# A change to a kernel

A Trainium2 kernel in raw Bass. Each change is traced through the code before it is run; then its result is given, and at the end why.

## The inputs

From the reference program:

~~~python
kernel_name = 'mk_adj_resnorm_d1_adj_r2_ecdd06'
_drawn_inputs = setup_inputs
def setup_inputs(seed: int=0):
    np.random.seed(seed)
    _w = jnp.asarray
    def _rec_inputs():
        import jax
        import jax.numpy as jnp
        _gk = jax.random.key(seed)
        x = 7.22e-05 + 1 * jax.random.normal(jax.random.fold_in(_gk, 1), (4096, 512), jnp.float32)
        _w = (1.0 + jnp.arange(4096, dtype=jnp.float32)) ** (-0.5)
        _w = _w / _w.mean()
        _pij = jnp.clip(0.000488281 * _w[:, None] * _w[None, :], 0.0, 1.0)
        _a = jax.random.uniform(jax.random.fold_in(_gk, 2), (4096, 4096)) < _pij
        _af = _a.astype(jnp.float32)
        adj = _af
        return (x, adj)
    x, adj = _rec_inputs()
    def _L0_gnn_setup():
        import jax, jax.numpy as jnp
        import numpy as np
        N = 4096
        D = 512
        key = jax.random.key(seed)
        ks = jax.random.split(key, 13)
        w_scale = 1.0 / np.sqrt(D)
        inp = {'query': jax.random.normal(ks[0], (N, D), dtype=jnp.float32), 'key': jax.random.normal(ks[1], (N, D), dtype=jnp.float32), 'value': jax.random.normal(ks[2], (N, D), dtype=jnp.float32), 'adj_matrix': jax.random.randint(ks[3], (N, N), 0, 2).astype(jnp.float32), 'Wq': jax.random.normal(ks[4], (D, D), dtype=jnp.float32) * w_scale, 'bq': jax.random.normal(ks[5], (D,), dtype=jnp.float32) * 0.01, 'Wk': jax.random.normal(ks[6], (D, D), dtype=jnp.float32) * w_scale, 'bk': jax.random.normal(ks[7], (D,), dtype=jnp.float32) * 0.01, 'Wv': jax.random.normal(ks[8], (D, D), dtype=jnp.float32) * w_scale, 'bv': jax.random.normal(ks[9], (D,), dtype=jnp.float32) * 0.01, 'Wm': jax.random.normal(ks[10], (D, D), dtype=jnp.float32) * w_scale, 'bm': jax.random.normal(ks[11], (D,), dtype=jnp.float32) * 0.01}
        return inp
    _L0_gnn_all = _L0_gnn_setup()
    _L0_gnn_in = {k: v for k, v in _L0_gnn_all.items() if k in ('key', 'value', 'Wq', 'bq', 'Wk', 'bk', 'Wv', 'bv', 'Wm', 'bm')}
    del _L0_gnn_all
    return {'x': x, 'adj': adj, 'L0_gnn_key': _L0_gnn_in['key'], 'L0_gnn_value': _L0_gnn_in['value'], 'L0_gnn_Wq': _L0_gnn_in['Wq'], 'L0_gnn_bq': _L0_gnn_in['bq'], 'L0_gnn_Wk': _L0_gnn_in['Wk'], 'L0_gnn_bk': _L0_gnn_in['bk'], 'L0_gnn_Wv': _L0_gnn_in['Wv'], 'L0_gnn_bv': _L0_gnn_in['bv'], 'L0_gnn_Wm': _L0_gnn_in['Wm'], 'L0_gnn_bm': _L0_gnn_in['bm']}
def setup_inputs(seed=0):
    import zlib
    import numpy as np
    out = dict(_drawn_inputs(seed))
    spreads = {}
    factors = {'L0_gnn_bq': 61.364, 'L0_gnn_bk': 64.0, 'L0_gnn_bv': 6.99, 'L0_gnn_bm': 6.509}
    for name, (base, spread) in spreads.items():
        noise = np.random.default_rng([zlib.crc32(name.encode()), seed]).standard_normal(out[name].shape)
        drawn = base * np.exp(spread * noise) if base else spread * noise
        out[name] = jnp.asarray(drawn.astype(out[name].dtype))
    for name, factor in factors.items():
        out[name] = (out[name] * factor).astype(out[name].dtype)
    return out
~~~

## The kernel

This version passes the check below. Parts that the changes do not touch are left out, as marked.

~~~python
from contextlib import ExitStack, contextmanager
import concourse.bass as bass
from concourse import mybir
F32 = mybir.dt.float32
BF16 = mybir.dt.bfloat16
I32 = mybir.dt.int32
ALU = mybir.AluOpType
ACT = mybir.ActivationFunctionType
AX_X = mybir.AxisListType.X
P = 128
N = 4096
D = 512
DC = D // P
T = N // P
HT = T // 2
G8 = P // HT
GK = N // G8
CH = 3
SLOTS = CH * P
GS = SLOTS // G8
SPC = P // G8
MAXR = -(-GK // GS)
NB = N // 512
HALVES = 2 * T
KV = 3
INV_SCALE = 1.0 / float(N) ** 0.5
MASKED = -1e9
TINY = 1e-5
C_ID = 0
C_DESC = C_ID + P
C_GRP = C_DESC + GK
C_SEL = C_GRP + P
C_BK = C_SEL + HT
C_BA = C_BK + 1
C_THR = C_BA + T
C_NEG = C_THR + MAXR - 1
C_EPS = C_NEG + 1
C_B = C_EPS + 1
C_ALL = C_B + 3 * DC
@contextmanager
def strided(eng, start, stop, step):
    with eng.Fori(0, (stop - start) // step) as m:
        yield m * step + start
def build(nc, adj_tiles, adj_cols, kv_rows, value, x, xT, wq, wk, wv, wmT, bm, consts, out):
    with ExitStack() as ctx:
        def sb(name, shape, dt=F32):
            return ctx.enter_context(nc.sbuf_tensor(name, shape, dt))
        def sem(name):
            return ctx.enter_context(nc.semaphore(name))
        bank = [ctx.enter_context(nc.psum_tensor(f"bank{i}", [P, 512], F32)) for i in range(8)]
        cst = sb("cst", [P, C_ALL])
# ... lines 52 to 54 left out
        tile_select = cst[:, C_SEL:C_SEL + HT]
        qT = sb("qT", [P, DC, N])
        G = sb("G", [P, DC, D])
        beta = sb("beta", [P, D])
        vsum = sb("vsum", [P, D])
        ones = sb("ones", [P, P])
        left = sb("left", [P, 2, GK])
# ... lines 62 to 67 left out
        small = sb("small", [P, 64])
        rounds_i = sb("rounds_i", [1, 1], I32)
        O = sb("O", [P, T, D])
# ... lines 71 to 73 left out
        xT_buf = [o_flat[:, 10240 + i * 2048:10240 + (i + 1) * 2048].rearrange("p (d n) -> p d n", d=DC)
                  for i in range(2)]
        v_buf = [o_flat[:, 14336 + i * 1024:14336 + (i + 1) * 1024] for i in range(2)]
        kv = sb("kv", [P, KV, CH, 2 * D])
        kv_flat = kv[:, :, :, :].rearrange("p b c d -> p (b c d)")
        w_left = kv_flat[:, 0:2048].rearrange("p (e d) -> p e d", e=DC)
        w_right = kv_flat[:, 2048:4096].rearrange("p (e d) -> p e d", e=DC)
        beta_row = kv_flat[0:1, 4096:4096 + D]
        bm_row = kv_flat[0:1, 4608:4608 + D]
        adj_g = sb("adj_g", [P, KV, CH, P])
        keyT = sb("keyT", [P, CH, D])
        v_acc = keyT[:, 0:2, :].rearrange("p c d -> p (c d)")
        counted = keyT[:, 2, :]
        work = sb("work", [P, 2064])
        prodT = work[:, 0:2 * SLOTS].rearrange("p (b s) -> p b s", b=2)
        probT = work[:, 2 * SLOTS:4 * SLOTS].rearrange("p (b s) -> p b s", b=2)
        score = work[:, 4 * SLOTS:5 * SLOTS]
        M = work[:, 0:DC * D].rearrange("p (a d) -> p a d", a=DC)
        u_col = work[:, 2048:2052]
        w_col = work[:, 2052:2056]
# ... lines 94 to 103 left out
        spread = sb("spread", [P, CH, G8, SPC])
# ... lines 105 to 119 left out
        weights2_in = sem("weights2_in")
        bm_in = sem("bm_in")
        filled = sem("filled")
        prep_ps = sem("prep_ps")
        prep_sb = sem("prep_sb")
        adj_in = [sem(f"adj_in{i}") for i in range(4)]
        xT_in = [sem(f"xT_in{i}") for i in range(2)]
        v_in = [sem(f"v_in{i}") for i in range(2)]
        v_added = sem("v_added")
        joined_sb = sem("joined_sb")
        joined_used = sem("joined_used")
        q_ps = sem("q_ps")
        q_sb = sem("q_sb")
        c_ps = sem("c_ps")
        c_sb = sem("c_sb")
        left_sb = sem("left_sb")
        lead_sb = sem("lead_sb")
        lead_ps = sem("lead_ps")
        kv_zeroed = sem("kv_zeroed")
        rounds_ready = sem("rounds_ready")
        took = sem("took")
        spread_sb = sem("spread_sb")
        spread_ps = sem("spread_ps")
# ... lines 143 to 183 left out
        FILLS = 5
        TAKES = 4 * GS // 8
# ... lines 186 to 188 left out
        def one(ap, i):
            return ap[bass.ds(i, 1)].rearrange("a p n -> p (a n)")
        def cols(ap, start, n):
            return ap[:, bass.ds(start, n)]
        def wait_apart(eng, s, value):
            eng.wait_ge(s, value)
            eng.sem_inc(passed, 1)
# ... lines 196 to 204 left out
        def more_rounds(eng):
            eng.wait_ge(rounds_ready, 1)
            n = eng.value_load(rounds_i[0:1, 0:1], min_val=0, max_val=MAXR - 1)
            with eng.If(n > 0):
                with eng.Fori(0, n) as m:
                    yield m + 1
        IN_BUF = [len(range(b, T, KV)) for b in range(KV)]
        block = ctx.enter_context(nc.Block())
        @block.sync
        def _(sp):
            sp.dma_start(cst[:, :], consts).then_inc(cst_in, 16)
            sp.dma_start(w_left, wq.rearrange("(e p) d -> p e d", p=P)).then_inc(weights_in, 16)
            sp.dma_start(w_right, wk.rearrange("(e p) d -> p e d", p=P)).then_inc(weights_in, 16)
            sp.dma_start(bm_row, bm).then_inc(bm_in, 16)
            def load_values(b, i):
                sp.wait_ge(v_added, b + 1)
                sp.dma_start(v_buf[i], one(v_rows, b)).then_inc(v_in[i], 16)
            def load_xT(nb, j):
                sp.wait_ge(c_ps, nb + 1)
                sp.dma_start(xT_buf[j], xT[bass.ds(nb, 1)].rearrange("a p d n -> p (a d) n")
                             ).then_inc(xT_in[j], 16)
            def load_block(nb, values, before):
                for i in range(8):
                    sp.wait_ge(joined_sb, nb * 8 + (i + 1))
                    sp.dma_start(adj_buf[i % 4], one(adj_tiles, nb * 8 + i)).then_inc(adj_in[i % 4], 16)
                    if i == 1 and values:
                        for k in range(2):
                            load_values(nb * 2 + (2 + k), k)
                    if i == 3 and before is not None:
                        load_xT(nb - 1, before)
            for k in range(2):
                load_values(k, k)
            load_block(0, True, None)
            with strided(sp, 1, NB - 1, 2) as nb:
                for j in range(2):
                    load_block(nb + j, True, j)
            load_block(NB - 1, False, (NB - 2) % 2)
            load_xT(NB - 1, (NB - 1) % 2)
            sp.wait_ge(end_sb, 1)
            for i in range(4):
                sp.dma_start(x_buf[i], x_tiles[i]).then_inc(x_in[i], 16)
            def store(t, s):
                sp.wait_ge(fin_sb, t + 1)
                sp.dma_start(one(out_tiles, t), fin_buf[s % 2]).then_inc(stored[s % 2], 16)
            with strided(sp, 0, T - 4, 4) as t:
                for j in range(4):
                    store(t + j, j)
                    sp.dma_start(x_buf[j], one(x_tiles, t + (j + 4))).then_inc(x_in[j], 16)
            for t in range(T - 4, T):
                store(t, t)
            for i in range(2):
                sp.wait_ge(stored[i], 16 * (T // 2) + 16)
        @block.gpsimd
        def _(pool):
            nc.gpsimd.memset(v_acc, 0.0).then_inc(v_added, 2)
            def add_values(start, stop):
                with strided(pool, start, stop, 2) as b:
                    for j in range(2):
                        pool.wait_ge(v_in[j], b * 8 + 16)
                        pool.wait_ge(v_added, b + (j + 2))
                        nc.gpsimd.tensor_tensor(v_acc, v_acc, v_buf[j], ALU.add).then_inc(v_added, 1)
            add_values(0, 6)
            pool.wait_ge(prep_ps, 2 * DC + 5)
            pool.wait_ge(prep_sb, 2 * DC + 5)
            nc.gpsimd.memset(kv_flat, 0.0).then_inc(kv_zeroed, 1)
            add_values(6, 2 * NB)
            pool.wait_ge(kv_zeroed, 1)
            def gather(r, t, b, wait):
                n = r * T + t
                if wait:
                    wait_apart(pool, prodT_sb, n - (KV - 1))
                nc.gpsimd.tensor_copy(index_now[:, b, :], index[:, bass.ds(t, 1), :].rearrange("p a c -> p (a c)")
                                      ).then_inc(index_copied, 1)
                wait_apart(pool, index_copied, n + 1)
                for c in range(CH):
                    pool.indirect_dma_start(
                        adj_g[:, b, c, :], None, adj_cols,
                        bass.IndirectOffsetOnAxis(index_now[:, b, CH + c:CH + c + 1], 0),
                    ).then_inc(gathered[b], 16)
                if wait:
                    wait_apart(pool, pv_ps, n - (KV - 1))
                for c in range(CH):
                    pool.indirect_dma_start(
                        kv[:, b, c, :], None, kv_rows,
                        bass.IndirectOffsetOnAxis(index_now[:, b, c:c + 1], 0),
                        bounds_check=N - 1, oob_is_err=False,
                    ).then_inc(gathered[b], 16)
            def gather_round(r):
                wait_apart(pool, index_ready, r * (4 * CH) + 2 * CH)
                for t in range(KV + 2):
                    gather(r, t, t % KV, t >= KV)
                with strided(pool, KV + 2, HT - 2, KV) as t:
                    for j in range(KV):
                        gather(r, t + j, (KV + 2 + j) % KV, True)
                for t in range(HT - 2, HT + 1):
                    if t == HT:
                        wait_apart(pool, index_ready, r * (4 * CH) + 4 * CH)
                    gather(r, t, t % KV, True)
                with strided(pool, HT + 1, T, KV) as t:
                    for j in range(KV):
                        gather(r, t + j, (HT + 1 + j) % KV, True)
            gather_round(0)
            with more_rounds(pool) as r:
                gather_round(r)
            pool.wait_ge(end_sb, 1)
            with strided(pool, 0, T, 4) as t:
                for j in range(4):
                    pool.wait_ge(x_in[j], t * 4 + 16)
                    nc.gpsimd.tensor_tensor(x_buf[j], x_buf[j], beta[:, :], ALU.add).then_inc(xb_sb, 1)
        @block.tensor
        def _(pe):
# ... lines 316 to 319 left out
            pe.wait_ge(weights_in, 32)
            def scan(nb, h, i):
                wait_apart(pe, joined_sb, nb * 8 + (i + 5))
                for gg in range(G8 // 2):
                    m = i * (G8 // 2) + gg
                    at = (127 - m + h * (NB // 2) * DC * G8) - nb * (DC * G8)
                    mm = nc.tensor.matmul(bank[h][:, :], cols(one_hot, at, P),
                                          joined[i % 2][:, gg * GK:(gg + 1) * GK],
                                          start=False, stop=False, skip_group_check=True)
                mm.then_inc(joined_used, 1)
            for h in range(2):
                nc.tensor.matmul(bank[h][:, 0:P], one_hot[:, P:2 * P], one_hot[:, P:2 * P], start=True, stop=False,
                                 skip_group_check=True)
            for a in range(DC):
                for e in range(DC):
                    mm = nc.tensor.matmul(bank[4 + a][:, :], w_left[:, e, a * P:(a + 1) * P], w_right[:, e, :],
                                          start=(e == 0), stop=(e == DC - 1))
                mm.then_inc(prep_ps, 1)
                scan(0, 0, 2 * a)
                scan(0, 0, 2 * a + 1)
            bias = [cst[:, C_B + i * DC:C_B + (i + 1) * DC] for i in range(3)]
            for n, (w, b) in enumerate(((w_right, 0), (w_left, 1))):
                for a in range(DC):
                    for e in range(DC):
                        mm = nc.tensor.matmul(bank[2][:, n * DC + a:n * DC + a + 1], w[:, e, a * P:(a + 1) * P],
                                              bias[b][:, e:e + 1], start=(e == 0), stop=(e == DC - 1))
                mm.then_inc(prep_ps, 1)
            nc.tensor.matmul(bank[3][:, 0:DC], ones[:, :], small[:, 0:DC], start=True, stop=True
                             ).then_inc(prep_ps, 1)
            for a in range(DC):
                scan(1, 0, 2 * a)
                scan(1, 0, 2 * a + 1)
                if a == 0:
                    pe.wait_ge(weights2_in, 32)
                    pe.wait_ge(prep_sb, DC + 3)
                for e in range(DC):
                    mm = nc.tensor.matmul(bank[4 + a][:, :], w_left[:, e, a * P:(a + 1) * P], w_right[:, e, :],
                                          start=(e == 0), stop=(e == DC - 1))
                mm.then_inc(prep_ps, 1)
            for e in range(DC):
                mm = nc.tensor.matmul(bank[2][0:1, :], bias[2][:, e:e + 1], w_right[:, e, :],
                                      start=(e == 0), stop=(e == DC - 1))
            mm.then_inc(prep_ps, 1)
            pe.wait_ge(prep_sb, 2 * DC + 4)
            nc.tensor.matmul(bank[3][:, :], ones[0:1, :], beta_row, start=True, stop=True).then_inc(prep_ps, 1)
            pe.wait_ge(prep_sb, 2 * DC + 5)
            def project(nb, j, a):
                if a == 0:
                    pe.wait_ge(xT_in[j], nb * 8 + (16 - 8 * j))
                pe.wait_ge(q_sb, nb * DC + (a + 1))
                for d in range(DC):
                    mm = nc.tensor.matmul(bank[2 + a % 2][:, :], M[:, d, a * P:(a + 1) * P],
                                          xT_buf[j][:, d, :], start=(d == 0), stop=(d == DC - 1))
                mm.then_inc(q_ps, 1)
            def project_c(nb, j):
                pe.wait_ge(c_sb, nb + 1)
                for k in range(4):
                    for d in range(DC):
                        mm = nc.tensor.matmul(bank[4 + j][:, k:k + 1],
                                              xT_buf[j][:, d, k * P:(k + 1) * P], w_col[:, d:d + 1],
                                              start=(d == 0), stop=(d == DC - 1))
                mm.then_inc(c_ps, 1)
            def two_blocks(nb, h):
                for j in range(2):
                    for a in range(DC):
                        project(nb + (j - 2), j, a)
                        scan(nb + j, h, 2 * a)
                        scan(nb + j, h, 2 * a + 1)
                    project_c(nb + (j - 2), j)
            for nb in range(2, NB // 2, 2):
                two_blocks(nb, 0)
            with strided(pe, NB // 2, NB, 2) as nb:
                two_blocks(nb, 1)
            for a in range(DC):
                project(NB - 2, 0, a)
            project_c(NB - 2, 0)
            pe.wait_ge(v_added, 2 + 2 * NB)
            pe.wait_ge(lead_sb, 5)
            for k in range(2):
                mm = nc.tensor.matmul(bank[0][:, :], ones[:, :], v_acc[:, k * D:(k + 1) * D],
                                      start=(k == 0), stop=(k == 1))
            mm.then_inc(lead_ps, 1)
            nc.tensor.matmul(bank[1][0:1, 0:P], small[:, 42:43], ident, start=True, stop=True).then_inc(lead_ps, 1)
            def spread_slots(r, h):
                for c in range(CH):
                    pe.wait_ge(spread_sb, r * (2 * CH) + (h * CH + c + 1))
                    nc.tensor.matmul(bank[6 + h][:, c * HT:(c + 1) * HT],
                                     spread[:, c, :, :].rearrange("p g s -> p (g s)"), tile_select,
                                     start=True, stop=True).then_inc(spread_ps, 1)
            spread_slots(0, 0)
            for a in range(DC):
                project(NB - 1, 1, a)
            project_c(NB - 1, 1)
            pe.wait_ge(q_sb, NB * DC + 2)
            pe.wait_ge(c_sb, NB + 2)
            nc.tensor.transpose(bank[2][0:T, 0:P], c_cols[:, :], ident).then_inc(lead_ps, 1)
            spread_slots(0, 1)
            def attend(r):
                wait_apart(pe, index_ready, r * (4 * CH) + 4 * CH)
                def step(t, third, s, new, mid, old):
                    n, p = r * T + t, s % 2
                    def keys(c):
                        if not (s < 1 and c < 2):
                            pe.wait_ge(keyT_sb, n * CH + (c - 1))
                        ps = bank[4 + (s * CH + c) % 2]
                        for a in range(DC):
                            mm = nc.tensor.transpose(ps[:, a * P:(a + 1) * P], kv[:, s % KV, c, a * P:(a + 1) * P],
                                                     ident)
                        mm.then_inc(keyT_ps, 1)
                    def scores(c):
                        pe.wait_ge(keyT_sb, n * CH + (c + 1))
                        ps = bank[6 + p][:, c * P:(c + 1) * P]
                        for a in range(DC):
                            mm = nc.tensor.matmul(ps, keyT[:, c, a * P:(a + 1) * P], cols(qT[:, a, :], t * P, P),
                                                  start=False, stop=(a == DC - 1), skip_group_check=True)
                        return mm
                    def values(c):
                        return nc.tensor.matmul(bank[2 + p][:, :], probT[:, p, c * P:(c + 1) * P],
                                                kv[:, (s - 2) % KV, c, D:2 * D], start=(c == 0), stop=(c == CH - 1))
                    if old:
                        pe.wait_ge(probT_sb, n - 1)
                        if s >= 4:
                            pe.wait_ge(o_sb, n - 3)
                        for c in range(CH - 1):
                            values(c)
                    if mid:
                        pe.wait_ge(prodT_sb, n)
                        if s >= 2:
                            pe.wait_ge(masked, n - 1)
                        for c in range(CH):
                            mm = nc.tensor.transpose(bank[0][:, c * P:(c + 1) * P],
                                                     prodT[:, 1 - p, c * P:(c + 1) * P], ident)
                        mm.then_inc(prod_ps, 1)
                    if old:
                        values(CH - 1).then_inc(pv_ps, 1)
                    if new:
                        pe.wait_ge(gathered[s % KV], (r * IN_BUF[s % KV] + (third + 1)) * (32 * CH))
                        keys(0)
                        keys(1)
                    if new:
                        pe.wait_ge(c_ready, n + 1)
                        if s >= 2:
                            pe.wait_ge(prodT_sb, n - 1)
                        nc.tensor.matmul(bank[6 + p][:, 0:SLOTS], ones[:, :],
                                         c_diag[:, p, :].unsqueeze(1).broadcast_to([P, CH, P]),
                                         start=True, stop=False, skip_group_check=True)
                        scores(0)
                        keys(2)
                        scores(1)
                    if mid:
                        pe.wait_ge(weight_sb, n)
                        if s >= 2:
                            pe.wait_ge(probT_sb, n - 1)
                        for c in range(CH):
                            mm = nc.tensor.transpose(bank[1][:, c * P:(c + 1) * P], score[:, c * P:(c + 1) * P], ident)
                        mm.then_inc(probT_ps, 1)
                    if new:
                        scores(2).then_inc(score_ps, 1)
# ... lines 478 to 483 left out
            def out_step(t, s, new, old):
                if new:
# ... lines 486 to 488 left out
                    for a in range(DC):
                        mm = nc.tensor.transpose(bank[4 + s % 2][:, a * P:(a + 1) * P],
                                                 on_buf[s % 2][:, a * P:(a + 1) * P], ident)
                    mm.then_inc(onT_ps, 1)
                if old:
                    pe.wait_ge(onT_sb, t)
                    if s >= 3:
                        pe.wait_ge(y_sb, t - 2)
                    for a in range(DC):
                        mm = nc.tensor.matmul(bank[6 + s % 2][:, :], onT_buf[(s - 1) % 2][:, a, :], G[:, a, :],
                                              start=(a == 0), stop=(a == DC - 1))
                    mm.then_inc(y_ps, 1)
            for t in range(4):
                out_step(t, t, True, t >= 1)
            with strided(pe, 4, T, 4) as t:
                for j in range(4):
                    out_step(t + j, 4 + j, True, True)
            out_step(T, 4, False, True)
        @block.scalar
        def _(act):
            act.sem_inc(q_sb, 2)
            act.sem_inc(c_sb, 2)
            act.wait_ge(prep_ps, DC + 2)
            act.dma_start(w_left, wv.rearrange("(e p) d -> p e d", p=P)).then_inc(weights2_in, 16)
            act.dma_start(w_right, wmT.rearrange("(e p) d -> p e d", p=P)).then_inc(weights2_in, 16)
            act.wait_ge(prep_sb, DC + 3)
            with strided(act, 0, NB, 2) as nb:
                for j in range(2):
                    for a in range(DC):
                        act.wait_ge(q_ps, nb * DC + (DC * j + a + 1))
                        nc.scalar.activation(cols(qT[:, a, :], nb * 512 + 512 * j, 512), bank[2 + a % 2][:, :],
                                             ACT.Identity, bias=u_col[:, a:a + 1]).then_inc(q_sb, 1)
                    act.wait_ge(c_ps, nb + (j + 3))
                    nc.scalar.activation(cols(c_cols, nb * 4 + 4 * j, 4), bank[4 + j][:, 0:4],
                                         ACT.Identity, bias=kappa).then_inc(c_sb, 1)
            def attend(r, first):
                def size_of_scores(n):
                    act.wait_ge(prod_ps, n)
                    nc.scalar.activation(score, bank[0][:, 0:SLOTS], ACT.Abs).then_inc(abs_sb, 1)
                def step(t, third, s, new, mid, old):
                    n, p = r * T + t, s % 2
                    def copy_keys(c):
                        act.wait_ge(keyT_ps, n * CH + (c + 1))
                        if s >= 1:
                            act.wait_ge(score_ps, n)
                        nc.scalar.activation(keyT[:, c, :], bank[4 + (s * CH + c) % 2][:, :], ACT.Copy
                                             ).then_inc(keyT_sb, 1)
                    if mid:
                        size_of_scores(n)
                    if new:
                        copy_keys(0)
                        copy_keys(1)
                    if mid:
                        q = 1 - p
                        act.wait_ge(new_max_sb, n)
                        if not first:
                            nc.scalar.activation(alpha[:, q:q + 1], cols(neg_max, t - 1, 1), ACT.Exp,
                                                 bias=new_max[:, q:q + 1], scale=-1.0).then_inc(alpha_sb, 1)
                        nc.scalar.activation(p_rest[:, q:q + 1], cst[:, C_NEG:C_NEG + 1], ACT.Exp,
                                             bias=new_max[:, q:q + 1]).then_inc(exp_sb, 1)
                        nc.scalar.activation(score, score, ACT.Exp, bias=new_max[:, q:q + 1],
                                             accum_out=p_sum[:, q:q + 1]).then_inc(exp_sb, 1)
                    if new:
                        copy_keys(2)
                    if mid:
                        act.wait_ge(probT_ps, n)
                        if s >= 3:
                            act.wait_ge(pv_ps, n - 2)
                        nc.scalar.activation(probT[:, q, :], bank[1][:, 0:SLOTS], ACT.Copy).then_inc(probT_sb, 1)
                tile_steps(act, step)
            attend(0, True)
            with more_rounds(act) as r:
                attend(r, False)
            act.wait_ge(rest_sb, 1)
            nc.scalar.activation(p_all, neg_max[:, :], ACT.Exp, bias=cst[:, C_NEG:C_NEG + 1]).then_inc(end_exp, 1)
            def out_step(t, s, new, old):
                if new:
                    act.wait_ge(onT_ps, t + 1)
                    if s >= 2:
                        act.wait_ge(y_ps, t - 1)
                    nc.scalar.activation(onT_buf[s % 2].rearrange("p a r -> p (a r)"), bank[4 + s % 2][:, :], ACT.Copy
                                         ).then_inc(onT_sb, 1)
                if old:
                    act.wait_ge(mean_sb, t - 1)
                    nc.scalar.activation(std[:, s % 2:s % 2 + 1], mean_var[:, s % 2, 1:2], ACT.Sqrt,
                                         bias=cst[:, C_EPS:C_EPS + 1]).then_inc(std_sb, 1)
            for t in range(4):
                out_step(t, t, True, t >= 2)
# ... lines 577 to 582 left out
        def _(dve):
            dve.sem_inc(joined_sb, 4)
            dve.sem_inc(stored[0], 16)
            dve.sem_inc(stored[1], 16)
            nc.vector.memset(ones[:, :], 1.0).then_inc(filled, 1)
            nc.vector.memset(c_rows[:, :], 0.0).then_inc(filled, 1)
            nc.vector.memset(one_hot, 0.0).then_inc(filled, 1)
# ... lines 590 to 592 left out
            nc.vector.tensor_tensor(small[:, 0:DC], cst[:, C_B:C_B + DC], cst[:, C_B + DC:C_B + 2 * DC], ALU.mult
                                    ).then_inc(filled, 1)
            def join(k, i):
                dve.wait_ge(adj_in[i], (k - i) * 4 + 16)
                dve.wait_ge(joined_used, k + 1)
                nc.vector.tensor_scalar(joined[i % 2], adj_buf[i], 0.0, None, ALU.not_equal
                                        ).then_inc(joined_sb, 1)
            for a in range(DC):
                join(2 * a, 2 * a % 4)
                join(2 * a + 1, (2 * a + 1) % 4)
                dve.wait_ge(prep_ps, a + 1)
                nc.vector.tensor_scalar(M[:, a, :], bank[4 + a][:, :], INV_SCALE, None, ALU.mult).then_inc(prep_sb, 1)
            dve.wait_ge(prep_ps, DC + 2)
            nc.vector.tensor_scalar(u_col, bank[2][:, 0:DC], INV_SCALE, None, ALU.mult).then_inc(prep_sb, 1)
            nc.vector.tensor_scalar(w_col, bank[2][:, DC:2 * DC], INV_SCALE, None, ALU.mult).then_inc(prep_sb, 1)
            dve.wait_ge(prep_ps, DC + 3)
            nc.vector.tensor_scalar(small[:, 8:8 + DC], bank[3][:, 0:DC], INV_SCALE, 0.0, ALU.mult, ALU.add,
                                    accum_out=kappa).then_inc(prep_sb, 1)
            for a in range(DC):
                for k in (2 * a, 2 * a + 1):
                    join(8 + k, k % 4)
                dve.wait_ge(prep_ps, DC + 4 + a)
                nc.vector.tensor_copy(G[:, a, :], bank[4 + a][:, :]).then_inc(prep_sb, 1)
            dve.wait_ge(prep_ps, 2 * DC + 4)
            dve.wait_ge(bm_in, 16)
            nc.vector.tensor_tensor(beta_row, bank[2][0:1, :], bm_row, ALU.add).then_inc(prep_sb, 1)
            dve.wait_ge(prep_ps, 2 * DC + 5)
            nc.vector.tensor_copy(beta[:, :], bank[3][:, :]).then_inc(prep_sb, 1)
            with strided(dve, 16, HALVES, 4) as k:
                for i in range(4):
                    join(k + i, i)
            dve.wait_ge(joined_used, HALVES + 2)
            for h in range(2):
                nc.vector.scalar_tensor_tensor(left[:, h, :], bank[h][:, :], 0.0, descending, ALU.is_gt, ALU.mult
                                               ).then_inc(lead_sb, 1)
            for h in range(2):
                dve.wait_ge(lead_sb, 2 + h)
                nc.vector.tensor_scalar(counted, left[:, h, :], 0.0, 0.0, ALU.is_gt, ALU.add,
                                        accum_out=small[:, 40 + h:41 + h]).then_inc(lead_sb, 1)
            dve.wait_ge(lead_sb, 4)
            nc.vector.tensor_tensor(small[:, 42:43], small[:, 40:41], small[:, 41:42], ALU.max).then_inc(lead_sb, 1)
            def take(r, h):
                for i in range(0, GS, 8):
                    k = h * (TAKES // 2) + i // 4
                    if k:
                        wait_apart(dve, took, r * TAKES + k)
                    nc.vector.max(slots[:, h, i:i + 8], left[:, h, :]).then_inc(took, 1)
                    wait_apart(dve, took, r * TAKES + (k + 1))
                    nc.vector.match_replace(left[:, h, :], slots[:, h, i:i + 8], left[:, h, :], 0.0
                                            ).then_inc(took, 1)
                for c in range(CH):
                    nc.vector.tensor_tensor(spread[:, c, :, :], group_mask,
                                            slots[:, h, c * SPC:(c + 1) * SPC].unsqueeze(1)
                                            .broadcast_to([P, G8, SPC]), ALU.mult).then_inc(spread_sb, 1)
            def index_slots(r, h):
                dve.wait_ge(spread_ps, r * (2 * CH) + (h + 1) * CH)
                tiles = slice(h * HT, (h + 1) * HT)
                for c in range(CH):
                    v = bank[6 + h][:, c * HT:(c + 1) * HT]
                    nc.vector.tensor_scalar(index[:, tiles, c], v, -float(G8), cst[:, C_BK:C_BK + 1],
                                            ALU.mult, ALU.add).then_inc(index_ready, 1)
                    nc.vector.scalar_tensor_tensor(index[:, tiles, CH + c], v, -float(G8 * T),
                                                   cst[:, C_BA + h * HT:C_BA + (h + 1) * HT],
                                                   ALU.mult, ALU.add).then_inc(index_ready, 1)
            take(0, 0)
            dve.wait_ge(lead_ps, 1)
            nc.vector.tensor_copy(vsum[:, :], bank[0][:, :]).then_inc(lead_sb, 1)
            dve.wait_ge(lead_ps, 2)
            nc.vector.tensor_reduce(small[0:1, 43:44], bank[1][0:1, 0:P], AX_X, ALU.max).then_inc(lead_sb, 1)
            index_slots(0, 0)
            dve.wait_ge(lead_sb, 7)
            nc.vector.tensor_scalar(small[0:1, 44:44 + MAXR - 1], cst[0:1, C_THR:C_THR + MAXR - 1], small[0:1, 43:44],
                                    0.0, ALU.is_lt, ALU.add, accum_out=small[0:1, 60:61]).then_inc(lead_sb, 1)
            dve.wait_ge(lead_sb, 8)
            nc.vector.tensor_copy(rounds_i[:, :], small[0:1, 60:61]).then_inc(rounds_ready, 1)
            take(0, 1)
            dve.wait_ge(lead_ps, 3)
            nc.vector.tensor_copy(c_rows[0:T, :], bank[2][0:T, 0:P]).then_inc(lead_sb, 1)
            index_slots(0, 1)
            dve.wait_ge(lead_sb, 9)
            def attend(r, first):
                def step(t, third, s, new, mid, old):
                    n, p = r * T + t, s % 2
                    if new:
                        nc.vector.tensor_scalar(c_diag[:, p, :], c_rows[:, :], cols(ident, t, 1), None, ALU.mult
                                                ).then_inc(c_ready, 1)
                    if mid:
                        q = 1 - p
                        dve.wait_ge(prod_ps, n)
                        prod = bank[0][:, 0:SLOTS]
                        dve.wait_ge(abs_sb, n)
                        nc.vector.tensor_scalar(score, score, TINY, MASKED, ALU.is_lt, ALU.mult
                                                ).then_inc(tiny_sb, 1)
                        dve.wait_ge(tiny_sb, n)
                        nc.vector.tensor_tensor(score, score, prod, ALU.add).then_inc(masked, 1)
                        dve.wait_ge(masked, n)
                        nc.vector.tensor_reduce(chunk_max[:, q:q + 1], score, AX_X, ALU.max, negate=True
                                                ).then_inc(max_sb, 1)
                        dve.wait_ge(max_sb, n)
                        if first:
                            nc.vector.tensor_scalar(new_max[:, q:q + 1], chunk_max[:, q:q + 1], -MASKED, None,
                                                    ALU.min).then_inc(new_max_sb, 1)
                        else:
                            nc.vector.tensor_tensor(new_max[:, q:q + 1], chunk_max[:, q:q + 1],
                                                    cols(neg_max, t - 1, 1), ALU.min).then_inc(new_max_sb, 1)
                    if old:
                        dve.wait_ge(pv_ps, n - 1)
                        acc = O[:, bass.ds(t - 2, 1), :].rearrange("p a d -> p (a d)")
                        if first:
                            nc.vector.tensor_copy(acc, bank[2 + p][:, :]).then_inc(o_sb, 1)
                        else:
                            nc.vector.scalar_tensor_tensor(acc, acc, alpha[:, p:p + 1], bank[2 + p][:, :],
                                                           ALU.mult, ALU.add).then_inc(o_sb, 1)
                    if mid:
                        dve.wait_ge(exp_sb, n * 2)
                        nc.vector.tensor_scalar(score, score, p_rest[:, q:q + 1], None, ALU.subtract
                                                ).then_inc(weight_sb, 1)
                        l = cols(denom, t - 1, 1)
                        nc.vector.scalar_tensor_tensor(l if first else l_add[:, q:q + 1], p_rest[:, q:q + 1],
                                                       -float(SLOTS), p_sum[:, q:q + 1], ALU.mult, ALU.add
                                                       ).then_inc(denom_sb if first else sum_sb, 1)
                        if not first:
                            dve.wait_ge(alpha_sb, n - T)
                            dve.wait_ge(sum_sb, n - T)
                            nc.vector.scalar_tensor_tensor(l, l, alpha[:, q:q + 1], l_add[:, q:q + 1],
                                                           ALU.mult, ALU.add).then_inc(denom_sb, 1)
                        nc.vector.tensor_copy(cols(neg_max, t - 1, 1), new_max[:, q:q + 1]).then_inc(state_sb, 1)
                    if new:
                        dve.wait_ge(score_ps, n + 1)
                        nc.vector.tensor_tensor(prodT[:, p, :], bank[6 + p][:, 0:SLOTS],
                                                adj_g[:, s % KV, :, :].rearrange("p c r -> p (c r)"), ALU.mult
                                                ).then_inc(prodT_sb, 1)
                tile_steps(dve, step)
                dve.wait_ge(o_sb, r * T + T)
                dve.wait_ge(denom_sb, r * T + T)
                dve.wait_ge(state_sb, r * T + T)
# ... lines 729 to 804 left out
def kernel(x, adj, L0_gnn_key, L0_gnn_value, L0_gnn_Wq, L0_gnn_bq, L0_gnn_Wk, L0_gnn_bk, L0_gnn_Wv, L0_gnn_bv,
# ... lines 806 to 813 left out
    args = {n: nc.dram_tensor(n, a.shape, mybir.dt.from_np(a.dtype), kind="ExternalInput").ap()
            for n, a in arrays.items()}
    out = nc.dram_tensor("out", (N, D), F32, kind="ExternalOutput").ap()
# ... lines 817 to 820 left out
~~~

## The check

Each version is built for the chip and then run in the instruction-level simulator with its race detector on. The run must end, and the outputs must be finite and agree with the reference within bounds. A version can fail by a data race, a semaphore race, a deadlock, NaN or inf, wrong values, a read of memory that it has not written, or a refusal by the build. The simulator fills memory that was never written with NaN and refuses most reads of bytes that still belong to an earlier tile.

## Change 1, to the kernel above

~~~diff
--- before.py
+++ after.py
@@ -78,12 +78,15 @@
         kv_flat = kv[:, :, :, :].rearrange("p b c d -> p (b c d)")
         w_left = kv_flat[:, 0:2048].rearrange("p (e d) -> p e d", e=DC)
         w_right = kv_flat[:, 2048:4096].rearrange("p (e d) -> p e d", e=DC)
+        v_left = kv_flat[:, 5120:7168].rearrange("p (e d) -> p e d", e=DC)
+        m_right = kv_flat[:, 7168:9216].rearrange("p (e d) -> p e d", e=DC)
         beta_row = kv_flat[0:1, 4096:4096 + D]
         bm_row = kv_flat[0:1, 4608:4608 + D]
         adj_g = sb("adj_g", [P, KV, CH, P])
         keyT = sb("keyT", [P, CH, D])
         v_acc = keyT[:, 0:2, :].rearrange("p c d -> p (c d)")
         counted = keyT[:, 2, :]
+        c_part = keyT[:, 2, :]
         work = sb("work", [P, 2064])
         prodT = work[:, 0:2 * SLOTS].rearrange("p (b s) -> p b s", b=2)
         probT = work[:, 2 * SLOTS:4 * SLOTS].rearrange("p (b s) -> p b s", b=2)
@@ -130,6 +133,7 @@
         joined_used = sem("joined_used")
         q_ps = sem("q_ps")
         q_sb = sem("q_sb")
+        c_part_sb = sem("c_part_sb")
         c_ps = sem("c_ps")
         c_sb = sem("c_sb")
         left_sb = sem("left_sb")
@@ -223,23 +227,25 @@
                 sp.wait_ge(c_ps, nb + 1)
                 sp.dma_start(xT_buf[j], xT[bass.ds(nb, 1)].rearrange("a p d n -> p (a d) n")
                              ).then_inc(xT_in[j], 16)
-            def load_block(nb, values, before):
+            def load_block(nb, j, first=False, values=True):
                 for i in range(8):
                     sp.wait_ge(joined_sb, nb * 8 + (i + 1))
                     sp.dma_start(adj_buf[i % 4], one(adj_tiles, nb * 8 + i)).then_inc(adj_in[i % 4], 16)
                     if i == 1 and values:
                         for k in range(2):
                             load_values(nb * 2 + (2 + k), k)
-                    if i == 3 and before is not None:
-                        load_xT(nb - 1, before)
+                    if i == 3:
+                        load_xT(nb, j)
+                    if i == 5 and first:
+                        sp.dma_start(v_left, wv.rearrange("(e p) d -> p e d", p=P)).then_inc(weights2_in, 16)
+                        sp.dma_start(m_right, wmT.rearrange("(e p) d -> p e d", p=P)).then_inc(weights2_in, 16)
             for k in range(2):
                 load_values(k, k)
-            load_block(0, True, None)
+            load_block(0, 0, first=True)
             with strided(sp, 1, NB - 1, 2) as nb:
                 for j in range(2):
-                    load_block(nb + j, True, j)
-            load_block(NB - 1, False, (NB - 2) % 2)
-            load_xT(NB - 1, (NB - 1) % 2)
+                    load_block(nb + j, (1 + j) % 2)
+            load_block(NB - 1, (NB - 1) % 2, values=False)
             sp.wait_ge(end_sb, 1)
             for i in range(4):
                 sp.dma_start(x_buf[i], x_tiles[i]).then_inc(x_in[i], 16)
@@ -346,23 +352,6 @@
                 mm.then_inc(prep_ps, 1)
             nc.tensor.matmul(bank[3][:, 0:DC], ones[:, :], small[:, 0:DC], start=True, stop=True
                              ).then_inc(prep_ps, 1)
-            for a in range(DC):
-                scan(1, 0, 2 * a)
-                scan(1, 0, 2 * a + 1)
-                if a == 0:
-                    pe.wait_ge(weights2_in, 32)
-                    pe.wait_ge(prep_sb, DC + 3)
-                for e in range(DC):
-                    mm = nc.tensor.matmul(bank[4 + a][:, :], w_left[:, e, a * P:(a + 1) * P], w_right[:, e, :],
-                                          start=(e == 0), stop=(e == DC - 1))
-                mm.then_inc(prep_ps, 1)
-            for e in range(DC):
-                mm = nc.tensor.matmul(bank[2][0:1, :], bias[2][:, e:e + 1], w_right[:, e, :],
-                                      start=(e == 0), stop=(e == DC - 1))
-            mm.then_inc(prep_ps, 1)
-            pe.wait_ge(prep_sb, 2 * DC + 4)
-            nc.tensor.matmul(bank[3][:, :], ones[0:1, :], beta_row, start=True, stop=True).then_inc(prep_ps, 1)
-            pe.wait_ge(prep_sb, 2 * DC + 5)
             def project(nb, j, a):
                 if a == 0:
                     pe.wait_ge(xT_in[j], nb * 8 + (16 - 8 * j))
@@ -372,27 +361,53 @@
                                           xT_buf[j][:, d, :], start=(d == 0), stop=(d == DC - 1))
                 mm.then_inc(q_ps, 1)
             def project_c(nb, j):
+                pe.wait_ge(c_part_sb, nb * DC + DC)
                 pe.wait_ge(c_sb, nb + 1)
                 for k in range(4):
-                    for d in range(DC):
-                        mm = nc.tensor.matmul(bank[4 + j][:, k:k + 1],
-                                              xT_buf[j][:, d, k * P:(k + 1) * P], w_col[:, d:d + 1],
-                                              start=(d == 0), stop=(d == DC - 1))
+                    mm = nc.tensor.matmul(bank[4 + j][:, k:k + 1], c_part[:, k * P:(k + 1) * P], ones[:, 0:1],
+                                          start=True, stop=True)
                 mm.then_inc(c_ps, 1)
-            def two_blocks(nb, h):
+            for a in range(DC):
+                scan(1, 0, 2 * a)
+                scan(1, 0, 2 * a + 1)
+                if a == 0:
+                    pe.wait_ge(weights2_in, 32)
+                    pe.wait_ge(prep_sb, DC + 3)
+                for e in range(DC):
+                    mm = nc.tensor.matmul(bank[4 + a][:, :], v_left[:, e, a * P:(a + 1) * P], m_right[:, e, :],
+                                          start=(e == 0), stop=(e == DC - 1))
+                mm.then_inc(prep_ps, 1)
+                project(0, 0, a)
+            pe.wait_ge(prep_sb, 2 * DC + 3)
+            for e in range(DC):
+                mm = nc.tensor.matmul(bank[6][0:1, :], bias[2][:, e:e + 1], m_right[:, e, :],
+                                      start=(e == 0), stop=(e == DC - 1))
+            mm.then_inc(prep_ps, 1)
+            project_c(0, 0)
+            pe.wait_ge(prep_sb, 2 * DC + 4)
+            nc.tensor.matmul(bank[7][:, :], ones[0:1, :], beta_row, start=True, stop=True).then_inc(prep_ps, 1)
+            def block_step(nb, j, h):
+                for a in range(DC):
+                    project(nb - 1, 1 - j, a)
+                    scan(nb, h, 2 * a)
+                    scan(nb, h, 2 * a + 1)
+                project_c(nb - 1, 1 - j)
+            for nb in range(2, NB // 2):
+                block_step(nb, nb % 2, 0)
+            with strided(pe, NB // 2, NB, 2) as nb:
                 for j in range(2):
-                    for a in range(DC):
-                        project(nb + (j - 2), j, a)
-                        scan(nb + j, h, 2 * a)
-                        scan(nb + j, h, 2 * a + 1)
-                    project_c(nb + (j - 2), j)
-            for nb in range(2, NB // 2, 2):
-                two_blocks(nb, 0)
-            with strided(pe, NB // 2, NB, 2) as nb:
-                two_blocks(nb, 1)
+                    block_step(nb + j, j, 1)
+            def spread_slots(r, h):
+                for c in range(CH):
+                    pe.wait_ge(spread_sb, r * (2 * CH) + (h * CH + c + 1))
+                    nc.tensor.matmul(bank[6 + h][:, c * HT:(c + 1) * HT],
+                                     spread[:, c, :, :].rearrange("p g s -> p (g s)"), tile_select,
+                                     start=True, stop=True).then_inc(spread_ps, 1)
+            pe.wait_ge(prep_sb, 2 * DC + 5)
+            spread_slots(0, 0)
             for a in range(DC):
-                project(NB - 2, 0, a)
-            project_c(NB - 2, 0)
+                project(NB - 1, 1, a)
+            project_c(NB - 1, 1)
             pe.wait_ge(v_added, 2 + 2 * NB)
             pe.wait_ge(lead_sb, 5)
             for k in range(2):
@@ -400,16 +415,6 @@
                                       start=(k == 0), stop=(k == 1))
             mm.then_inc(lead_ps, 1)
             nc.tensor.matmul(bank[1][0:1, 0:P], small[:, 42:43], ident, start=True, stop=True).then_inc(lead_ps, 1)
-            def spread_slots(r, h):
-                for c in range(CH):
-                    pe.wait_ge(spread_sb, r * (2 * CH) + (h * CH + c + 1))
-                    nc.tensor.matmul(bank[6 + h][:, c * HT:(c + 1) * HT],
-                                     spread[:, c, :, :].rearrange("p g s -> p (g s)"), tile_select,
-                                     start=True, stop=True).then_inc(spread_ps, 1)
-            spread_slots(0, 0)
-            for a in range(DC):
-                project(NB - 1, 1, a)
-            project_c(NB - 1, 1)
             pe.wait_ge(q_sb, NB * DC + 2)
             pe.wait_ge(c_sb, NB + 2)
             nc.tensor.transpose(bank[2][0:T, 0:P], c_cols[:, :], ident).then_inc(lead_ps, 1)
@@ -508,9 +513,6 @@
         def _(act):
             act.sem_inc(q_sb, 2)
             act.sem_inc(c_sb, 2)
-            act.wait_ge(prep_ps, DC + 2)
-            act.dma_start(w_left, wv.rearrange("(e p) d -> p e d", p=P)).then_inc(weights2_in, 16)
-            act.dma_start(w_right, wmT.rearrange("(e p) d -> p e d", p=P)).then_inc(weights2_in, 16)
             act.wait_ge(prep_sb, DC + 3)
             with strided(act, 0, NB, 2) as nb:
                 for j in range(2):
@@ -597,6 +599,23 @@
                 dve.wait_ge(joined_used, k + 1)
                 nc.vector.tensor_scalar(joined[i % 2], adj_buf[i], 0.0, None, ALU.not_equal
                                         ).then_inc(joined_sb, 1)
+            def project_c(nb, j):
+                dve.wait_ge(xT_in[j], nb * 8 + (16 - 8 * j))
+                dve.wait_ge(prep_sb, DC + 3)
+                dve.wait_ge(c_ps, nb + 2)
+                for d in range(DC):
+                    if d == 0:
+                        nc.vector.tensor_scalar(c_part, xT_buf[j][:, d, :], w_col[:, d:d + 1], None, ALU.mult
+                                                ).then_inc(c_part_sb, 1)
+                    else:
+                        dve.wait_ge(c_part_sb, nb * DC + d)
+                        nc.vector.scalar_tensor_tensor(c_part, xT_buf[j][:, d, :], w_col[:, d:d + 1], c_part,
+                                                       ALU.mult, ALU.add).then_inc(c_part_sb, 1)
+            def join_block(nb, j):
+                for i in range(8):
+                    join(nb * 8 + i, i % 4)
+                    if i == 4:
+                        project_c(nb - 1, 1 - j)
             for a in range(DC):
                 join(2 * a, 2 * a % 4)
                 join(2 * a + 1, (2 * a + 1) % 4)
@@ -608,29 +627,30 @@
             dve.wait_ge(prep_ps, DC + 3)
             nc.vector.tensor_scalar(small[:, 8:8 + DC], bank[3][:, 0:DC], INV_SCALE, 0.0, ALU.mult, ALU.add,
                                     accum_out=kappa).then_inc(prep_sb, 1)
+            join(8, 0)
+            join(9, 1)
             for a in range(DC):
-                for k in (2 * a, 2 * a + 1):
-                    join(8 + k, k % 4)
+                if a < DC - 1:
+                    for k in (2 * a + 2, 2 * a + 3):
+                        join(8 + k, k % 4)
+                if a == 2:
+                    project_c(0, 0)
                 dve.wait_ge(prep_ps, DC + 4 + a)
                 nc.vector.tensor_copy(G[:, a, :], bank[4 + a][:, :]).then_inc(prep_sb, 1)
             dve.wait_ge(prep_ps, 2 * DC + 4)
             dve.wait_ge(bm_in, 16)
-            nc.vector.tensor_tensor(beta_row, bank[2][0:1, :], bm_row, ALU.add).then_inc(prep_sb, 1)
+            nc.vector.tensor_tensor(beta_row, bank[6][0:1, :], bm_row, ALU.add).then_inc(prep_sb, 1)
             dve.wait_ge(prep_ps, 2 * DC + 5)
-            nc.vector.tensor_copy(beta[:, :], bank[3][:, :]).then_inc(prep_sb, 1)
-            with strided(dve, 16, HALVES, 4) as k:
-                for i in range(4):
-                    join(k + i, i)
-            dve.wait_ge(joined_used, HALVES + 2)
-            for h in range(2):
+            nc.vector.tensor_copy(beta[:, :], bank[7][:, :]).then_inc(prep_sb, 1)
+            def number_joined(h):
+                dve.wait_ge(joined_used, (h + 1) * (HALVES // 2) + 2)
                 nc.vector.scalar_tensor_tensor(left[:, h, :], bank[h][:, :], 0.0, descending, ALU.is_gt, ALU.mult
                                                ).then_inc(lead_sb, 1)
-            for h in range(2):
-                dve.wait_ge(lead_sb, 2 + h)
+                dve.wait_ge(lead_sb, 2 * h + 1)
+                dve.wait_ge(c_ps, h * (NB // 2) + (NB // 2 + 1))
                 nc.vector.tensor_scalar(counted, left[:, h, :], 0.0, 0.0, ALU.is_gt, ALU.add,
                                         accum_out=small[:, 40 + h:41 + h]).then_inc(lead_sb, 1)
-            dve.wait_ge(lead_sb, 4)
-            nc.vector.tensor_tensor(small[:, 42:43], small[:, 40:41], small[:, 41:42], ALU.max).then_inc(lead_sb, 1)
+                dve.wait_ge(lead_sb, 2 * h + 2)
             def take(r, h):
                 for i in range(0, GS, 8):
                     k = h * (TAKES // 2) + i // 4
@@ -654,22 +674,30 @@
                     nc.vector.scalar_tensor_tensor(index[:, tiles, CH + c], v, -float(G8 * T),
                                                    cst[:, C_BA + h * HT:C_BA + (h + 1) * HT],
                                                    ALU.mult, ALU.add).then_inc(index_ready, 1)
+            for nb in range(2, NB // 2):
+                join_block(nb, nb % 2)
+            number_joined(0)
             take(0, 0)
+            with strided(dve, NB // 2, NB, 2) as nb:
+                for j in range(2):
+                    join_block(nb + j, j)
+            index_slots(0, 0)
+            project_c(NB - 1, 1)
+            number_joined(1)
+            nc.vector.tensor_tensor(small[:, 42:43], small[:, 40:41], small[:, 41:42], ALU.max).then_inc(lead_sb, 1)
+            take(0, 1)
             dve.wait_ge(lead_ps, 1)
             nc.vector.tensor_copy(vsum[:, :], bank[0][:, :]).then_inc(lead_sb, 1)
             dve.wait_ge(lead_ps, 2)
             nc.vector.tensor_reduce(small[0:1, 43:44], bank[1][0:1, 0:P], AX_X, ALU.max).then_inc(lead_sb, 1)
-            index_slots(0, 0)
-            dve.wait_ge(lead_sb, 7)
-            nc.vector.tensor_scalar(small[0:1, 44:44 + MAXR - 1], cst[0:1, C_THR:C_THR + MAXR - 1], small[0:1, 43:44],
-                                    0.0, ALU.is_lt, ALU.add, accum_out=small[0:1, 60:61]).then_inc(lead_sb, 1)
-            dve.wait_ge(lead_sb, 8)
-            nc.vector.tensor_copy(rounds_i[:, :], small[0:1, 60:61]).then_inc(rounds_ready, 1)
-            take(0, 1)
             dve.wait_ge(lead_ps, 3)
             nc.vector.tensor_copy(c_rows[0:T, :], bank[2][0:T, 0:P]).then_inc(lead_sb, 1)
             index_slots(0, 1)
+            dve.wait_ge(lead_sb, 8)
+            nc.vector.tensor_scalar(small[0:1, 44:44 + MAXR - 1], cst[0:1, C_THR:C_THR + MAXR - 1], small[0:1, 43:44],
+                                    0.0, ALU.is_lt, ALU.add, accum_out=small[0:1, 60:61]).then_inc(lead_sb, 1)
             dve.wait_ge(lead_sb, 9)
+            nc.vector.tensor_copy(rounds_i[:, :], small[0:1, 60:61]).then_inc(rounds_ready, 1)
             def attend(r, first):
                 def step(t, third, s, new, mid, old):
                     n, p = r * T + t, s % 2
~~~

### Trace

1. The hunks in order.
 - Aliases: `v_left`, `m_right` are kv_flat columns 5120:7168 and 7168:9216; `c_part` is `keyT[:, 2, :]`.
 - Semaphore `c_part_sb` is added.
 - SP: `load_block` loads xT of its own block at i=3 and wv/wmT at i=5 of block 0.
 - PE: G is computed from the new aliases, `project(0, 0, a)` is interleaved, the beta row goes to bank 6 and beta to bank 7. `project_c` sums `c_part` with `ones`. Projection lags the scan by one block. `spread_slots(0, 0)` moves ahead of the `v_added` and `lead_sb` waits.
 - ACT: the two weight loads go.
 - DVE: `project_c`, `join_block` and `number_joined(h)` are added; `take`, `index_slots` and the rounds count are reordered.

2. Do the new weights fit? kv_flat has 3·3·1024 = 9216 columns, so `m_right` ends exactly at the tensor's end. The bias rows use 4096:5120 and `w_right` ends at 4096, so all are disjoint. The old ACT wait on `prep_ps` protected w_left/w_right from overwriting by the wv/wmT loads, and those loads no longer overwrite them. Pool's `memset(kv_flat)` waits `prep_ps` 13 and `prep_sb` 13, after the last PE reads of `m_right`. PE waits `weights2_in` 32, the full sum of two DMAs. This closes.

3. Prep counts. `prep_ps`: M 4, u and w 6, kappa 7, G 11, beta row 12, beta 13. `prep_sb`: M 4, u/w 6, kappa 7, G 11, beta_row 12, beta 13. PE waits `prep_sb` 11 before the beta row enters bank 6, which held G[2], and 12 before bank 7, which held G[3]. Bank 2 and bank 3 had their readers finished by `prep_sb` 7 before `project(0, 0, 0)`. The counts agree.

4. Initial values. Part of PE's opening lines is left out. ACT waits `c_ps` nb+j+3 for block nb+j, and DVE's `project_c(0, 0)` waits 2, so the printed waits fit a starting 2, with each block adding one. After block n `c_ps` is n+3. `joined_used` likewise starts at 2, since `HALVES + 2` meant all scans.

5. Does the startup lock up? Scan 8 needs `joined_sb` 13, reached by join 8 (4+9). Joins 8, 9, 10, 11 come before DVE waits `prep_ps` 8; PE reaches G[0] after scans 8 and 9. Join 13 needs `joined_used` 14, scan 11, which PE issues before G[1]. At a=2, join 15 needs 16, scan 13, before G[2]. SP's loads of xT(0) and xT(1) need `c_ps` 1 and 2, already met. `load_values` 4 and 5 need `v_added` 5 and 6, given by Pool's adds before its prep wait. Blocks 6 and 7 need 7 and 8, met by adds 0 to 5. No cycle here.

6. PE's `project_c(0, 0)` waits `c_part_sb` 4. DVE produces these at a=2, before the G[2] copy, while PE has already waited `prep_sb` 11. Bank 4 held G[0], copied by then. The beta steps on both sides then follow in matching order.

7. Is xT_buf reloaded under DVE's reads? `load_xT(nb+2)` waits `c_ps` nb+3, raised by PE's block nb, which waited `c_part_sb` nb·4+4, all four DVE reads. Block 3's load waits `c_ps` 4, so both readers of block 1 are done. For the arrival, `nb * 8 + (16 - 8 * j)` gives 16 at nb=0, 16 at nb=1, and 64 at nb=7 (the fourth load into buffer 1). Closed.

8. Is `c_part` safe from block to block? DVE's first write for nb waits `c_ps` nb+2, which is PE's completion of block nb−1: 2 at nb=0, 3 at nb=1, 9 at nb=7. The chained accumulations wait `c_part_sb` nb·4+d. The Trainium skill's VectorE page says the drain does not protect a same-engine read after write, and these waits supply that protection. The ordering between blocks holds. In values, four d-products summed over partitions by ones equals the former dot product.

9. `counted` and `c_part` are the same bytes, `keyT[:, 2, :]`. At h=0 DVE has run `project_c` of 0, 1, 2: block 0 in prep, 1 in `join_block(2)`, 2 in `join_block(3)`. `number_joined(0)` waits `c_ps` 0+5 = 5, which is block 2 finished on PE (2+3). The count write then has no outstanding reader. `joined_used` 34 covers the 32 scans of bank 0. Safe.

10. At h=1 the order differs. DVE runs joins for blocks 4 to 7, which include `project_c` of 3 to 6, then `index_slots(0, 0)`, then `project_c(NB - 1, 1)`, then `number_joined(1)`. The latest `c_part` writer is block 7. The wait is `c_ps` 1·4+(4+1) = 9. Block 7 on PE raises it to 10; 9 is block 6 finished, already required at the head of DVE's own block 7 `project_c`. So the wait adds nothing.

11. Does anything else order PE's block 7 read before the count write? PE after its scans runs `spread_slots(0, 0)`, four `project(NB - 1, 1, a)`, then `project_c(NB - 1, 1)`, whose matmuls read `c_part` and raise `c_ps` to 10. DVE waits `joined_used` 66 (scans, all earlier), `lead_sb` 3 (its own left write), and `c_ps` 9. `index_slots` waited `spread_ps` 3, also earlier. None comes from PE's final reads. The write of `counted` and those four matmul reads are therefore unordered. The sequence has `c_part_sb` 32 in one direction only. If PE is late, 0/1 flags would enter c for the last 512 columns as well.

12. Remaining order. `lead_sb`: 1, 2, 3, 4, max 5, vsum 6, reduce 7, c_rows 8, threshold 9; the waits 5, 8, 9 match. `lead_ps` 1, 2, 3 follow PE's order. PE's block 7 `project_c` needs `c_sb` 8 and `c_part_sb` 32, both reachable. `index_slots(0, 0)` needs spread matmuls that PE issues before anything depending on later DVE work. No deadlock appears. Where `slots`, `joined` and `index` lie in memory is partly left out, so nothing is concluded about aliases there.

13. Weighing. The operands are legal SBUF or PSUM ones and the counters progress. The fault met is the second `counted` write over `c_part`, guarded one block too low (9 where the last reader gives 10). It is unordered on every schedule, and corrupted values are only a possible consequence. The race detector should report it first.

Verdict before the run: it fails with a data race (chance of passing: 4 in 100).

### Result

The version failed with a data race.

~~~text
RaceCondition: Single-core race (core 0)
READ(keyT) without proper synchronization with prior op WRITE(keyT) which is DVE instruction #139, but this READ is only synchronized with DVE instructions through #137.
Prior Instruction I-5093 : DVE TensorScalarPtr wait:S[c_ps]>=9 out=[dt.float32@keyT_set+1024:[[1536, 128], [1, 512]], dt.float32@small_set+41:[[64, 128], [1, 1]]] in=[dt.float32@left_set+512:[[1024, 128], [1, 512]], 0, 0] op0=AluOpType.is_gt reverse0=False op1=AluOpType.add reverse1=False apply_transpose=False is_tensor_scalar_addr=False is_scalar_tensor_tensor=False is_tensor_tensor_scan=False negate_second_output=False  update:S[lead_sb]++1
Current Instruction I-2506 :  PE Matmult wait:S[c_sb]>=8 out=[dt.float32@bank5_set:[[512, 128], [1, 1]]] in=[dt.float32@ones_set:[[128, 128], [1, 1]], dt.float32@keyT_set+1024:[[1536, 128], [1, 128]]] start_tensor_calc=True stop_tensor_calc=True tile_size=(128, 128) tile_position=(0, 0) 
~~~

## Trying a fix

Steps 10 and 11 found this fault. PE I-2506, waiting `c_sb` 8, reads `c_part` at keyT+1024; DVE #139 (I-5093), waiting `c_ps` 9, writes `counted` there. The wait must reach 5 for h=0 and 10 for h=1, covering block 7's last matmul.

~~~diff
--- before.py
+++ after.py
@@ -648,5 +648,5 @@
                                                ).then_inc(lead_sb, 1)
                 dve.wait_ge(lead_sb, 2 * h + 1)
-                dve.wait_ge(c_ps, h * (NB // 2) + (NB // 2 + 1))
+                dve.wait_ge(c_ps, (h + 1) * (NB // 2 + 1))
                 nc.vector.tensor_scalar(counted, left[:, h, :], 0.0, 0.0, ALU.is_gt, ALU.add,
                                         accum_out=small[:, 40 + h:41 + h]).then_inc(lead_sb, 1)
~~~

The threshold becomes 5 and 10, so the second `counted` write follows every block 7 read of `c_part`. PE reaches 10 using `c_part_sb` 32 and earlier projections, none of which needs that write; `lead_sb` 5 is awaited only afterwards, so no deadlock is expected. The remaining risk is an overlap in left-out lines, such as where `slots` lies now that `take(0, 0)` precedes later joins. The printed counts otherwise close, which favours a pass. Chance of passing: 84 in 100.

The patched version passed the check.

The pass confirms that thresholds 5 and 10 order both `counted` writes after the PE reads, and that the longer wait causes no deadlock; the patched version was not run on a chip. It cures the fault and keeps the whole change. It gives up the overlap of the second count with PE's block 7 `c_part` matmuls. The worry over where `slots` lies rested on left-out lines, and the check found nothing there.

## Why change 1 failed

A scratch buffer may be overwritten once the count raised by its last reader has been awaited, and `c_ps` stands at n + 3 after block n, as ACT's wait `nb + (j + 3)` shows. Before the change no `c_ps` wait had to guard the `counted` writes: PE's `project_c` read `xT_buf` and `w_col` directly and never these bytes.

A chip could be harmed: the Trainium skill's architecture page calls unsynced access by independent engines a real hazard, and 0/1 flags could replace partial sums of c. Not run on a chip.

The trace in hindsight. The cause was reached. Step 10 decided it with "9 is block 6 finished", and step 11 completed it by finding no other order against PE's last reads. The "prior" write in the message also shows that the case "If PE is late" in step 11 arose in the simulated order. Step 4 took the starting `c_ps` of 2 from printed waits because PE's opening lines are left out; the failing wait of 9 and the passing wait of 10 both fit it. Step 12 left the places of `slots`, `joined` and `index` open. The patched version keeps those orders, so the doubt is settled for the simulator only.

To carry over. When a new buffer shares bytes with an existing scratch output and one wait formula guards several overwrites, compute it for each call against the count that the last reader raises, here 10 for block 7 against a wait of 9. A call made after more uses than the formula counts needs a higher count, or another wait that orders it after the last reader.
